# A change to a kernel

A Trainium2 kernel in raw Bass. Each change is traced through the code before it is run; then its result is given, and at the end why.

## The inputs

From the reference program:

~~~python
kernel_name = 'mk_vit_tower_d1_tok_img768_r4_2c705b'
~~~

The reference program's inputs, by name, type and shape:

~~~text
x: float32 [32, 3, 96, 96]
L0_tok_W1: float32 [768, 768]
L0_tok_b1: float32 [768]
L0_tok_W2: float32 [768, 192]
L0_tok_b2: float32 [192]
L0_attn_W_qkv: float32 [192, 4608]
L0_attn_b_qkv: float32 [4608]
L0_attn_W_proj: float32 [1536, 192]
L0_attn_b_proj: float32 [192]
L0_ffn_gate_weight: float32 [16, 192]
L0_ffn_Wg: float32 [16, 768, 192]
L0_ffn_Wu: float32 [16, 768, 192]
L0_ffn_Wd: float32 [16, 192, 768]
L0_ffn_Ws_g: float32 [384, 192]
L0_ffn_Ws_u: float32 [384, 192]
L0_ffn_Ws_d: float32 [192, 384]
~~~

## The kernel

This version passes the check below. Parts that the changes do not touch are left out, as marked.

~~~python
from contextlib import ExitStack
import concourse.bass as bass
import concourse.mybir as mybir
F32 = mybir.dt.float32
F32R = mybir.dt.float32r
BF16 = mybir.dt.bfloat16
U32 = mybir.dt.uint32
ACT = mybir.ActivationFunctionType
ALU = mybir.AluOpType
AX = mybir.AxisListType
IMAGES, SEQ, D = 32, 36, 192
N = IMAGES * SEQ
PATCH = 16
IN_DIM = 3 * PATCH * PATCH
HID = 768
HEADS = 8
QKV = HEADS * D
E, F_EXP, TOP_K, F_SH = 16, 768, 2, 384
CAP = N * TOP_K // E
EPS = 1e-5
G = 288
NG = N // G
T = 96
NT = G // T
KI = IN_DIM // 128
KH = HID // 128
DM, DR = 128, D - 128
PAIR = 72
BP = 4
NB = G // 9 // BP
BW = BP * PAIR
NQK = 24
HC = CAP // 2
KF = F_EXP // 128
KS = F_SH // 128
ROUNDS = CAP // 8
LN_LINKS = 13
QP = 2 * QKV + QKV
WC = 768
NC = QP // WC
ds = bass.ds
def wait(eng, sem, value):
    if not isinstance(value, int) or value > 0:
        eng.wait_ge(sem, value)
class Chain:
    def __init__(self, eng, sem, start=0):
        self.eng, self.sem, self.n, self.off = eng, sem, start, 0
# ... lines 48 to 53 left out
    def end(self):
        assert self.n == self.per, (self.n, self.per)
def in_parts(pe, out, x, w, start, stop, w_stationary=False):
    (xh, xl, xs), (wh, wl, whh, wrl) = x, w
    passes = [(xh, wh), (xl, wh), (xh, wl), (xs, whh), (xs[0:DR], wrl)]
    for n, (a, b) in enumerate(passes):
        a, b = (b, a) if w_stationary else (a, b)
        ins = pe.matmul(out, a, b, start=(start and n == 0), stop=(stop and n == len(passes) - 1))
    return ins
def layer_norm(dve, link, src, ln, turn, s_var, s_std, s_xtok, spare):
    dve.memset(spare, 0.0)
    for t in range(NT):
        dve.bn_stats(ln["stats"][:, t, :], src(t)).then_inc(ln["s_stat"], 1)
# ... lines 67 to 71 left out
    ve, std, rs, rt = ln["ve"], ln["std"], ln["rs"], ln["rt"]
    dve.tensor_scalar(ve[:, :], ln["mv"][:, :, 1], EPS, None, ALU.add).then_inc(s_var, 1)
    dve.wait_ge(s_std, turn + 1)
    link(dve.reciprocal(rs[:, :], std[:, :]))
# ... lines 76 to 80 left out
        ins = dve.tensor_scalar(ln["xtok"][:, t, :], src(t), ln["mv"][:, t, 0:1], rs[:, t:t + 1],
                                ALU.subtract, ALU.mult)
        ins.then_inc(s_xtok, 1)
LN_LINKS = 6
OWNER = "AAAAAAAADADDADDADDADDADD" + "AD"
RING = len(OWNER)
RING_BANKS = [2, 3, 4, 5]
SCORE_BANKS = [2, 3, 0]
NSB = len(SCORE_BANKS)
AHEAD = 2
def owned(who, i):
    return OWNER[:i].count(who)
def vit_moe_kernel(nc, xT, W1, b1, W2, b2, Wqp, bqk, Wv, bv, bp, blocks, gateT, Wgu, Wd, Wsgu, Wsd, out):
    with ExitStack() as ctx:
        def sb(name, shape, dt=F32):
            return ctx.enter_context(nc.sbuf_tensor(name, shape, dt))
        def sem(name):
            return ctx.enter_context(nc.semaphore(name))
        out_rows = out.rearrange("a b c -> (a b) c")
        v_dram = nc.dram_tensor("v_scratch", [N, QKV], F32, kind="Internal").ap()
        x3_dram = nc.dram_tensor("x3_scratch", [N, D], F32, kind="Internal").ap()
        ident = sb("ident", [128, 128])
        h_all = sb("h_all", [T, NG * NT, D])
        x3Tm = sb("x3Tm", [DM, N])
        x3Tr128 = sb("x3Tr", [128, N])
        x3Tr = x3Tr128[0:DR]
# ... lines 107 to 114 left out
        B = [ctx.enter_context(nc.psum_tensor(f"bank{i}", [128, 512], F32)) for i in range(6)]
        ps67 = ctx.enter_context(nc.psum_tensor("bank67", [128, 1024], F32))
        B += [ps67[:, 0:512], ps67[:, 512:1024]]
        tok_ps = ps67[0:T, 0:NT * 256].rearrange("p (t c) -> p t c", t=NT)[:, :, 0:D]
        s_watt = sem("s_watt")
        s_rawm = sem("s_rawm")
        s_rawr = sem("s_rawr")
        s_him = sem("s_him")
        s_hir = sem("s_hir")
# ... lines 124 to 126 left out
        def sb(name, shape, dt=F32):
            return attn.enter_context(nc.sbuf_tensor(name, shape, dt))
# ... lines 129 to 135 left out
        bqks = sb("bqks", [128, NQK])
        bps = sb("bps", [T, D])
        blk = sb("blk", [2, 2 * PAIR])
        with ExitStack() as st:
            def sb(name, shape, dt=F32):
                return st.enter_context(nc.sbuf_tensor(name, shape, dt))
            def sem(name):
                return st.enter_context(nc.semaphore(name))
# ... lines 144 to 157 left out
            vtok = sb("vtok", [128, NT, QKV])
            s_id = sem("s_id")
# ... lines 160 to 167 left out
            s_hsum = sem("s_hsum")
# ... lines 169 to 177 left out
            s_rawv = sem("s_rawv")
            s_vhi = sem("s_vhi")
            s_vlo = sem("s_vlo")
            s_vout = [sem(f"s_vout{t}") for t in range(NT)]
            s_dve = sem("s_dve")
            ln["s_stat"] = sem("s_stat")
            block = st.enter_context(nc.Block())
            @block.sync
            def _(sp):
                def load_x(g, slot):
                    sp.dma_start(xs[:, slot, :, :], xT[g]).then_inc(s_x if g else s_x0, 16)
                def load_raw(c):
                    cs = ds(c * WC, WC)
                    wait(sp, s_spm, c)
                    sp.dma_start(raw[0][:, 0:WC], Wqp[0:DM, cs]).then_inc(s_rawm, 16)
                    wait(sp, s_spr, c)
                    sp.dma_start(raw[1][0:DR, 0:WC], Wqp[DM:D, cs]).then_inc(s_rawr, 16)
                    sp.dma_start(raw[1][DR:128, 0:WC], Wqp[DM:D, cs]).then_inc(s_rawr, 16)
                load_x(0, 0)
                for m in range(KH):
                    sp.dma_start(w1[:, m, :, :], W1[m]).then_inc(s_w1[m], 16)
                sp.dma_start(b1s[:, :], b1).then_inc(s_small, 16)
                sp.dma_start(b2s[:, :], b2.partition_broadcast(T)).then_inc(s_small, 16)
                sp.dma_start(bvs[:, :], bv.partition_broadcast(T)).then_inc(s_small, 16)
                sp.dma_start(w2[:, :, :], W2).then_inc(s_w2v, 16)
                load_x(1, 1)
                sp.dma_start(vtok[:, 0, :], Wv[0:DM, :]).then_inc(s_rawv, 16)
                sp.dma_start(vtok[0:DR, 1, :], Wv[DM:D, :]).then_inc(s_rawv, 16)
                sp.dma_start(vtok[DR:128, 1, :], Wv[DM:D, :]).then_inc(s_rawv, 16)
                load_raw(0)
                sp.wait_ge(s_tok1, KH + 1)
                load_x(2, 0)
                load_raw(1)
                sp.dma_start(bqks[:, :], bqk).then_inc(s_watt, 16)
                sp.dma_start(bps[:, :], bp.partition_broadcast(T)).then_inc(s_watt, 16)
                sp.dma_start(blk[:, :], blocks).then_inc(s_watt, 16)
                def stores(g):
                    for t in range(NT):
                        sp.wait_ge(s_vsb, g * 9 + 3 * t + 3)
                        sp.dma_start(v_dram[ds(g * G + t * T, T), :], vtok[0:T, t, :]).then_inc(s_vout[t], 16)
                stores(0)
                sp.wait_ge(s_tok1, 2 * KH + 1)
                load_x(3, 1)
                load_raw(2)
                load_raw(3)
                stores(1)
                load_raw(4)
                load_raw(5)
                for g in (NG - 2, NG - 1):
                    stores(g)
                for t in range(NT):
                    sp.wait_ge(s_vout[t], 16 * NG)
                sp.wait_ge(s_watt, 3 * 16)
            @block.gpsimd
            def _(pool):
                pool.memset(pspare[:, :], 0.0)
                pool.memset(ident[:, :], 0.0).then_inc(s_id, 1)
                pool.wait_ge(s_id, 1)
                pool.affine_select(out=ident[:, :], in_=ident[:, :], compare_op=ALU.not_equal, fill=1.0, base=0,
                                   pattern=[[-1, 128]], channel_multiplier=1).then_inc(s_id, 1)
                def low_parts(c):
                    cs = ds(c * WC, WC)
                    pool.wait_ge(s_him, c + 1)
                    pool.tensor_tensor(wl[:, cs], raw[0][:, 0:WC], wh[:, cs].bitcast(F32), ALU.subtract).then_inc(s_spm, 1)
                    pool.wait_ge(s_hir, c + 1)
                    pool.tensor_tensor(wrl[:, cs], raw[1][0:DR, 0:WC], whh[0:DR, cs].bitcast(F32),
                                       ALU.subtract).then_inc(s_spr, 1)
                def copies(g):
                    pool.wait_ge(s_x2d, g * 2 + 2)
                    for o, i in ((x2h, x2gh), (x2l, x2gl), (x2s, x2gs)):
                        pool.tensor_copy(o[:, ds(g * G, G)], i[:, :]).then_inc(s_x2T, 1)
                with pool.Fori(0, NG - 1) as g:
                    low_parts(2 * g)
                    copies(g)
                    low_parts(2 * g + 1)
                copies(NG - 1)
# ... lines 254 to 310 left out
            def _(act):
                def hidden(g, m):
                    act.wait_ge(s_tok1, g * KH + m + 1)
                    act.activation(hT[:, m, :], B[m % 2][:, 0:G], ACT.Relu, bias=b1s[:, m:m + 1]).then_inc(s_hT, 1)
                def root(g):
                    act.wait_ge(s_var, g + 1)
                    act.activation(std[:, :], ve[:, :], ACT.Sqrt).then_inc(s_std, 1)
                def turned(g):
                    act.wait_ge(s_x2ps, g + 1)
                    wait(act, s_x2T, g * 3)
                    act.activation(x2gh[:, :], B[2][:, 0:G], ACT.Copy).then_inc(s_x2a, 1)
                    act.activation(x2gs[0:DR, :], B[3][0:DR, 0:G], ACT.Copy).then_inc(s_x2a, 1)
                act.wait_ge(s_small, 48)
                for m in range(KH):
                    hidden(0, m)
                def high_parts(c):
                    cs = ds(c * WC, WC)
                    act.wait_ge(s_rawm, 16 * c + 16)
                    act.activation(wh[:, cs], raw[0][:, 0:WC], ACT.Copy).then_inc(s_him, 1)
                    act.wait_ge(s_rawr, 32 * c + 32)
                    act.activation(whh[:, cs], raw[1][:, 0:WC], ACT.Copy).then_inc(s_hir, 1)
                def turn(g):
                    hidden(g + 1, 0)
                    root(g)
                    for m in range(1, KH):
                        hidden(g + 1, m)
                        if m == 2 and isinstance(g, int):
                            act.wait_ge(s_rawv, 48)
                            act.activation(wvh[:, :], vtok[:, 0, :], ACT.Copy).then_inc(s_vhi, 1)
                            act.activation(wvhh[:, :], vtok[:, 1, :], ACT.Copy).then_inc(s_vhi, 1)
                        if m == 3:
                            high_parts(2 * g)
                    turned(g)
                    high_parts(2 * g + 1)
                turn(0)
                with act.Fori(1, NG - 1) as g:
                    turn(g)
                root(NG - 1)
                turned(NG - 1)
            @block.vector
            def _(dve):
                link = Chain(dve, s_dve)
                dve.wait_ge(s_small, 48)
                def group(g):
                    link.loop(g, LN_LINKS + 1)
                    dve.wait_ge(s_tok2, g + 1)
                    wait(dve, s_x2ps, g)
                    dve.tensor_tensor(hsum[:, :, :], tok_ps, b2s[:, None, :].broadcast_to([T, NT, D]),
                                      ALU.add).then_inc(s_hsum, 1)
                    dve.wait_ge(s_hsum, g + 1)
                    link(dve.tensor_scalar(h_all[:, ds(g * NT, NT), :], hsum[:, :, :], 0.0, None, ALU.max))
                    layer_norm(dve, link, lambda t: h_all[:, ds(g * NT + t, 1), :].rearrange("p a d -> p (a d)"),
                               ln, g, s_var, s_std, s_xtok, spare)
                    if isinstance(g, int):
                        dve.wait_ge(s_vhi, 1)
                        dve.tensor_tensor(wvl[:, :], vtok[:, 0, :], wvh[:, :].bitcast(F32), ALU.subtract).then_inc(s_vlo, 1)
                        dve.wait_ge(s_vhi, 2)
                        dve.tensor_tensor(wvrl[:, :], vtok[0:DR, 1, :], wvhh[0:DR, :].bitcast(F32),
                                          ALU.subtract).then_inc(s_vlo, 1)
                    dve.wait_ge(s_x2a, g * 2 + 1)
                    dve.tensor_tensor(x2gl[:, :], B[2][:, 0:G], x2gh[:, :].bitcast(F32),
                                      ALU.subtract).then_inc(s_x2d, 1)
                    dve.wait_ge(s_x2a, g * 2 + 2)
                    dve.tensor_tensor(x2gs[DR:128, :], B[3][0:DR, 0:G], x2gs[0:DR, :].bitcast(F32),
                                      ALU.subtract).then_inc(s_x2d, 1)
                    for t in range(NT):
                        wait(dve, s_vout[t], g * 16)
                        for c in range(3):
                            i = 3 * t + c
                            cs = slice(c * 512, (c + 1) * 512)
                            dve.wait_ge(s_v, g * 9 + i + 1)
                            dve.tensor_tensor(vtok[0:T, t, cs], B[4 + i % 2][0:T, :], bvs[:, cs],
                                              ALU.add).then_inc(s_vsb, 1)
                    link.end()
                group(0)
                with dve.Fori(1, NG) as g:
                    group(g)
        with ExitStack() as st:
            def sb(name, shape, dt=F32):
                return st.enter_context(nc.sbuf_tensor(name, shape, dt))
            def sem(name):
                return st.enter_context(nc.semaphore(name))
# ... lines 393 to 425 left out
            s_var = sem("s_var2")
            s_std = sem("s_std2")
            s_xtok = sem("s_xtok2")
            s_x3out = sem("s_x3out")
            s_dve = sem("s_dve2")
            ln["s_stat"] = sem("s_stat2")
            block = st.enter_context(nc.Block())
# ... lines 433 to 441 left out
            def _(sp):
                def group(g):
                    wait(sp, s_o, g * NB)
                    sp.dma_start(vp[:, :, :], v_dram[ds(g * G, G), :].rearrange(
                        "(n t) (j d) -> (t j) n d", t=9, j=HEADS)).then_inc(s_vin, 16)
                    sp.wait_ge(s_xtok, g * NT + NT)
                    for t in range(NT):
                        sp.dma_start(x3_dram[ds(g * G + t * T, T), :], xtok[:, t, :]).then_inc(s_x3out, 16)
                group(0)
                with sp.Fori(1, NG) as g:
                    group(g)
                sp.wait_ge(s_x3out, 16 * NT * NG)
            @block.tensor
            def _(pe):
                def ring_free(g, i):
# ... lines 457 to 459 left out
                def x3_turn(g, at):
# ... lines 461 to 468 left out
                    ins.then_inc(s_qk, 1)
                def scores(g, b):
                    if b >= NSB:
                        pe.wait_ge(s_sub, g * NB + b - NSB + 1)
                    for p in range(BP):
                        o = B[SCORE_BANKS[b % NSB]][0:PAIR, p * PAIR:(p + 1) * PAIR]
                        ts = slice((b * BP + p) * 9, (b * BP + p + 1) * 9)
                        pe.matmul(o, blkb[:, 0:PAIR], blkb[:, PAIR:2 * PAIR], start=True, stop=False)
                        pe.matmul(o, qm[:, ts, :].rearrange("p t j -> p (t j)"),
                                  km[:, ts, :].rearrange("p t j -> p (t j)"), start=False, stop=False)
                        ins = pe.matmul(o, qr[:, ts, :].rearrange("p t j -> p (t j)"),
                                        kr[:, ts, :].rearrange("p t j -> p (t j)"), start=False, stop=True)
                    ins.then_inc(s_e, 1)
# ... lines 482 to 499 left out
                def project(g, t, batches, j0, j1):
                    pe.wait_ge(s_ol, 2 * (g * NB + batches))
                    ts = slice(t * T, (t + 1) * T)
                    for j in range(j0, j1):
                        cs = slice(2 * QKV + j * D, 2 * QKV + (j + 1) * D)
                        ins = in_parts(pe, proj_ps[t], (oh[:, ts, j], ol[:, ts, j], os_[:, ts, j]),
                                       (wh[:, cs], wl[:, cs], whh[:, cs], wrl[:, cs]), j == 0, j == HEADS - 1)
                    return ins
                def group(g):
                    first = isinstance(g, int)
                    for i in range(NQK):
                        ring_free(g, i)
                        cs, ts = slice(i * 128, (i + 1) * 128), ds(g * G, G)
                        in_parts(pe, bank(i)[:, 0:G], (x2h[:, ts], x2l[:, ts], x2s[:, ts]),
                                 (wh[:, cs], wl[:, cs], whh[:, cs], wrl[:, cs]), True, True, w_stationary=True).then_inc(s_qk, 1)
                    if not first:
                        x3_turn(g - 1, NQK)
                    last = NQK if first else RING
                    pe.wait_ge(s_qka, evacuated("A", g, last))
                    pe.wait_ge(s_qkd, evacuated("D", g, last))
                    pe.wait_ge(s_vin, g * 16 + 16)
                    for b in range(AHEAD):
                        scores(g, b)
                    for b in range(NB):
                        if b + AHEAD < NB:
                            scores(g, b + AHEAD)
                        if b == NB - 2:
                            wait(pe, s_hsum, g)
                            project(g, 0, 3, 0, HEADS // 2)
                        if b == NB - 1:
                            project(g, 0, 3, HEADS // 2, HEADS)
                        turn_probs(g, b)
                        if b >= 1:
                            weigh(g, b - 1)
                    project(g, 1, 6, 0, HEADS // 2)
                    weigh(g, NB - 1)
                    project(g, 1, 6, HEADS // 2, HEADS)
                    project(g, 2, NB, 0, HEADS).then_inc(s_proj, 1)
                pe.wait_ge(s_watt, 3 * 16)
                pe.wait_ge(s_blk, 1)
                group(0)
                with pe.Fori(1, NG) as g:
                    group(g)
                x3_turn(NG - 1, 0)
            def part(o, b):
                return o[:, b * 36:(b + 1) * 36, :].rearrange("p t j -> p (t j)")
            def ring_item(eng, g, i, evac):
                eng.wait_ge(s_qk, items(g) + i + 1)
                m, r = (qm, qr) if i < NQK // 2 else (km, kr)
                p, w = (i % 12) // 3, i % 3
                wait(eng, s_e, g * NB)
                if w < 2:
                    return evac(m[:, :, 2 * p + w], bank(i)[:, 0:G], bqks[:, i:i + 1])
# ... lines 553 to 555 left out
            def _(act):
                def evac(o, i, bias):
                    return act.activation(o, i, ACT.Identity, bias=bias)
                def root(g):
                    act.wait_ge(s_var, g + 1)
                    act.activation(std[:, :], ve[:, :], ACT.Sqrt).then_inc(s_std, 1)
                def x3_main(g, at):
                    act.wait_ge(s_qk, items(g + 1) + at + 1)
                    act.activation(x3Tm[:, ds(g * G, G)], bank(at)[:, 0:G], ACT.Copy).then_inc(s_qka, 1)
                def exps(g, b):
                    act.wait_ge(s_sub, g * NB + b + 1)
                    act.activation(pr[:, b % 4, :, :], pr[:, b % 4, :, :], ACT.Exp).then_inc(s_exp, 1)
                def output(g, b):
                    act.wait_ge(s_o, g * NB + b + 1)
                    if not isinstance(g, int):
                        act.wait_ge(s_proj, g)
                    act.activation(part(oh, b), B[6][:, 0:BW], ACT.Copy).then_inc(s_oh, 1)
                    act.activation(part(os_, b)[0:DR], B[7][0:DR, 0:BW], ACT.Copy).then_inc(s_oh, 1)
                def group(g):
                    for i in range(NQK):
                        if OWNER[i] == "A":
                            ring_item(act, g, i, evac).then_inc(s_qka, 1)
                        if i == 3 and not isinstance(g, int):
                            root(g - 1)
                    if not isinstance(g, int):
                        x3_main(g - 1, NQK)
                    for b in range(AHEAD):
                        exps(g, b)
                    for b in range(NB):
                        act.wait_ge(s_at, g * NB + b + 1)
                        if not isinstance(g, int) or b >= 2:
                            act.wait_ge(s_o, g * NB + b - 1)
                        act.activation(pt[:, b % 2, :], B[4 + b % 2][0:PAIR, 0:BW], ACT.Copy,
                                       scale=float(D) ** -0.5).then_inc(s_atsb, 1)
                        if b + AHEAD < NB:
                            exps(g, b + AHEAD)
                        if b >= 1:
                            output(g, b - 1)
                    output(g, NB - 1)
                group(0)
                with act.Fori(1, NG) as g:
                    group(g)
                root(NG - 1)
                x3_main(NG - 1, 0)
            @block.gpsimd
            def _(pool):
                with pool.Fori(0, NG) as g:
                    for b in range(NB):
                        pool.wait_ge(s_rec, g * NB + b + 1)
                        pool.tensor_tensor(pr[:, b % 4, :, :], pr[:, b % 4, :, :],
                                           ri[:, b % 4, :].unsqueeze(2).broadcast_to([PAIR, BP, PAIR]),
                                           ALU.mult).then_inc(s_prob, 1)
            @block.vector
            def _(dve):
# ... lines 610 to 612 left out
                def x3_rest(g, at):
                    dve.wait_ge(s_qk, items(g + 1) + at + 2)
                    dve.tensor_copy(x3Tr[:, ds(g * G, G)], bank(at + 1)[0:DR, 0:G]).then_inc(s_qkd, 1)
                def close(g):
                    link.loop(g, LN_LINKS + 1)
                    dve.wait_ge(s_proj, g + 1)
                    if not isinstance(g, int) or g > 0:
                        dve.wait_ge(s_qk, items(g) + RING)
                        dve.wait_ge(s_x3out, g * NT * 16)
                    dve.tensor_tensor(hsum[:, 0:2, :], B[1][0:T, 0:512].rearrange("p (t c) -> p t c", t=2)[:, :, 0:D],
                                      bps[:, None, :].broadcast_to([T, 2, D]), ALU.add)
                    dve.tensor_tensor(hsum[:, 2, :], proj_ps[2], bps[:, :], ALU.add).then_inc(s_hsum, 1)
                    dve.wait_ge(s_hsum, g + 1)
                    hg = h_all[:, ds(g * NT, NT), :]
                    link(dve.tensor_tensor(hg, hg, hsum[:, :, :], ALU.add))
                    layer_norm(dve, link, lambda t: h_all[:, ds(g * NT + t, 1), :].rearrange("p a d -> p (a d)"),
                               ln, g, s_var, s_std, s_xtok, spare)
                    link.end()
                def centre(g, b):
# ... lines 632 to 637 left out
                    dve.tensor_tensor(pr[:, b % 4, :, :], sc,
                                      mx[:, b % 4, :].unsqueeze(2).broadcast_to([PAIR, BP, PAIR]),
                                      ALU.subtract).then_inc(s_sub, 1)
                def sums(g, b):
                    dve.wait_ge(s_exp, g * NB + b + 1)
                    dve.tensor_reduce(sm[:, b % 4, :], pr[:, b % 4, :, :], AX.X, ALU.add).then_inc(s_sum, 1)
                    dve.wait_ge(s_sum, g * NB + b + 1)
                    if not isinstance(g, int) or g > 0 or b >= 4:
                        dve.wait_ge(s_prob, g * NB + b - 3)
                    dve.reciprocal(ri[:, b % 4, :], sm[:, b % 4, :]).then_inc(s_rec, 1)
                def output_low(g, b):
                    dve.wait_ge(s_oh, 2 * (g * NB + b) + 1)
                    dve.tensor_tensor(part(ol, b), B[6][:, 0:BW], part(oh, b).bitcast(F32),
                                      ALU.subtract).then_inc(s_ol, 1)
                    dve.wait_ge(s_oh, 2 * (g * NB + b) + 2)
                    dve.tensor_tensor(part(os_, b)[DR:128], B[7][0:DR, 0:BW],
                                      part(os_, b)[0:DR].bitcast(F32), ALU.subtract).then_inc(s_ol, 1)
                def group(g):
                    for i in range(NQK):
                        if OWNER[i] == "D":
                            ring_item(dve, g, i, evac).then_inc(s_qkd, 1)
                    if not isinstance(g, int) or g > 0:
                        x3_rest(g - 1, NQK)
                    for b in range(AHEAD):
                        centre(g, b)
                        sums(g, b)
                    for b in range(NB):
                        if b + AHEAD < NB:
                            centre(g, b + AHEAD)
                            sums(g, b + AHEAD)
                        if b >= 1:
                            output_low(g, b - 1)
                    output_low(g, NB - 1)
                dve.tensor_copy(blkb[:, :], blk[:, :]).then_inc(s_blk, 1)
                group(0)
                close(0)
                group(1)
                with dve.Fori(2, NG) as g:
                    close(g - 1)
                    group(g)
                close(NG - 1)
                x3_rest(NG - 1, 0)
        attn.close()
        with ExitStack() as st:
            def sb(name, shape, dt=F32):
                return st.enter_context(nc.sbuf_tensor(name, shape, dt))
            def sem(name):
                return st.enter_context(nc.semaphore(name))
            gm = sb("gm", [DM, E])
            gr = sb("gr", [DR, E])
            wsm = sb("wsm", [DM, 2 * F_SH])
            wsr = sb("wsr", [DR, 2 * F_SH])
            wsd = sb("wsd", [128, KS, D])
            sgate = sb("sgate", [128, 2, G])
            sup = sb("sup", [128, 2, G])
            sa = sb("sa", [128, KS, G])
            ysh = sb("ysh", [T, NT, D])
            sc = sb("sc", [E, N])
            tops = sb("tops", [E, CAP])
            topi = sb("topi", [E, CAP], U32)
            topf = sb("topf", [E, CAP])
            idx = sb("idx", [HC, 2, E], U32)
            scr = sb("scr", [HC, 2, E])
# ... lines 701 to 709 left out
            aT = [sb(f"aT{u}", [128, KF, CAP]) for u in range(2)]
            ys = [sb(f"ys{u}", [HC, 2, D]) for u in range(2)]
            s_ws = sem("s_ws")
            s_rps = sem("s_rps")
            s_sc = sem("s_sc")
            s_top = sem("s_top")
            s_topT = sem("s_topT")
            s_idx = sem("s_idx")
            s_sg = sem("s_sg")
            s_sga = sem("s_sga")
            s_sa = sem("s_sa")
# ... lines 721 to 740 left out
            ITEMS = KF // 2
            @block.sync
            def _(sp):
                sp.dma_start(gm[:, :], gateT[0:DM, :]).then_inc(s_ws, 16)
                sp.dma_start(gr[:, :], gateT[DM:D, :]).then_inc(s_ws, 16)
                sp.dma_start(wsm[:, :], Wsgu[0:DM, :]).then_inc(s_ws, 16)
                sp.dma_start(wsr[:, :], Wsgu[DM:D, :]).then_inc(s_ws, 16)
                sp.dma_start(wsd[:, :, :], Wsd).then_inc(s_ws, 16)
                def load_gu(e, u):
                    sp.dma_start(wgm[u][:, :], Wgu[ds(e, 1), 0:DM, :].rearrange("a p f -> (a p) f")).then_inc(s_wgu[u], 16)
                    sp.dma_start(wgr[u][:, :], Wgu[ds(e, 1), DM:D, :].rearrange("a p f -> (a p) f")).then_inc(s_wgu[u], 16)
                def load_d(e, u):
                    sp.dma_start(wd[u][:, :, :], Wd[ds(e, 1)].rearrange("a p k d -> (a p) k d")).then_inc(s_wd[u], 16)
                for e in range(2):
                    load_gu(e, e)
                    load_d(e, e)
                with sp.Fori(0, NG) as g:
                    sp.wait_ge(s_ysh, g + 1)
                    for t in range(NT):
                        sp.dma_start(out_rows[ds(g * G + t * T, T), :], ysh[:, t, :]).then_inc(s_init, 16)
                with sp.Fori(1, E // 2) as i:
                    for u in range(2):
                        e = 2 * i + u
                        sp.wait_ge(s_gu, (e - 2) * ITEMS + ITEMS)
                        load_gu(e, u)
                        sp.wait_ge(s_y, e - 1)
                        load_d(e, u)
            @block.tensor
            def _(pe):
                pe.wait_ge(s_ws, 5 * 16)
                for c in range(3):
                    cs = slice(c * 384, (c + 1) * 384)
                    pe.matmul(B[5 + c][0:E, 0:384], gm[:, :], x3Tm[:, cs], start=True, stop=False)
                    ins = pe.matmul(B[5 + c][0:E, 0:384], gr[:, :], x3Tr[:, cs], start=False, stop=True)
                ins.then_inc(s_rps, 1)
                def shared(g):
                    xm, xr = x3Tm[:, ds(g * G, G)], x3Tr[:, ds(g * G, G)]
                    for m in range(KS):
                        wait(pe, s_sga, g * KS + m)
                        for w in range(2):
                            o = B[w][:, 0:G]
                            fs = slice(w * F_SH + m * 128, w * F_SH + (m + 1) * 128)
                            pe.matmul(o, wsm[:, fs], xm, start=True, stop=False)
                            ins = pe.matmul(o, wsr[:, fs], xr, start=False, stop=True)
                        ins.then_inc(s_sg, 1)
                    pe.wait_ge(s_sa, g * KS + KS)
                    wait(pe, s_sda, g * NT)
                    for t in range(NT):
                        for k in range(KS):
                            ins = pe.matmul(B[2 + t][0:T, 0:D], sa[:, k, t * T:(t + 1) * T], wsd[:, k, :],
                                            start=(k == 0), stop=(k == KS - 1))
                    ins.then_inc(s_sd, 1)
                shared(0)
                with pe.Fori(1, NG) as g:
                    shared(g)
                pe.wait_ge(s_top, 3 * ROUNDS + 1)
                pe.wait_ge(s_sc, 3)
                for n in range(2):
                    for h in range(2):
                        src = (topf, tops)[n]
# ... lines 801 to 804 left out
                def turn_tokens(i, u):
                    e = 2 * i + u
                    pe.wait_ge(s_gath[u], 32 * i + 32)
                    wait(pe, s_xga, e)
                    wait(pe, s_xgd, e)
                    for h in range(2):
                        pe.transpose(B[5][:, h * HC:(h + 1) * HC], xg[u][:, h, 0:DM], ident[0:HC, 0:HC])
# ... lines 812 to 856 left out
                down(E // 2 - 1, 1)
            @block.scalar
            def _(act):
                act.wait_ge(s_rps, 1)
                for c in range(3):
                    act.activation(sc[:, c * 384:(c + 1) * 384], B[5 + c][0:E, 0:384], ACT.Sigmoid).then_inc(s_sc, 1)
                def shared(g):
                    for m in range(KS):
                        i = g * KS + m
                        act.wait_ge(s_sg, i + 1)
                        wait(act, s_sa, i)
                        act.activation(sgate[:, 0, :], B[0][:, 0:G], ACT.Silu)
                        act.activation(sup[:, 0, :], B[1][:, 0:G], ACT.Copy).then_inc(s_sga, 1)
                    act.wait_ge(s_sd, g + 1)
                    wait(act, s_init, g * NT * 16)
                    wait(act, s_ysh, g)
                    for t in range(NT):
                        act.activation(ysh[:, t, :], B[2 + t][0:T, 0:D], ACT.Copy).then_inc(s_sda, 1)
                shared(0)
                with act.Fori(1, NG) as g:
                    shared(g)
                def tokens_main(e, u):
                    act.wait_ge(s_xgt, e + 1)
                    act.activation(xgm[u][:, :], B[5][:, 0:CAP], ACT.Copy).then_inc(s_xga, 1)
                def silu(e, u, n):
                    r = (ITEMS * u + n) % 2
                    act.wait_ge(s_gu, e * ITEMS + n + 1)
                    act.activation(sl[:, r, :, :], B[r][:, 0:2 * CAP].rearrange("p (m c) -> p m c", m=2),
                                   ACT.Silu).then_inc(s_silu, 1)
                def turn(i, u):
                    e = 2 * i + u
                    silu(e, u, 0)
                    silu(e, u, 1)
                    if not isinstance(e, int) or e < E - 1:
                        tokens_main(e + 1, 1 - u)
                    silu(e, u, 2)
                tokens_main(0, 0)
                with act.Fori(0, E // 2 - 1) as i:
                    turn(i, 0)
                    turn(i, 1)
                turn(E // 2 - 1, 0)
                turn(E // 2 - 1, 1)
            @block.gpsimd
            def _(pool):
                def shared(g):
                    for m in range(KS):
                        pool.wait_ge(s_sga, g * KS + m + 1)
                        wait(pool, s_sd, g)
                        pool.tensor_tensor(sa[:, m, :], sgate[:, 0, :], sup[:, 0, :], ALU.mult).then_inc(s_sa, 1)
                    pool.wait_ge(s_sda, g * NT + NT)
                    pool.tensor_tensor(ysh[:, :, :], ysh[:, :, :], h_all[:, ds(g * NT, NT), :],
                                       ALU.add).then_inc(s_ysh, 1)
                shared(0)
                with pool.Fori(1, NG) as g:
                    shared(g)
                pool.wait_ge(s_idx, 2)
                def carry_wait(n):
                    wait(pool, s_carry, n)
                    pool.tensor_tensor(pspare[:, 0:1], pspare[:, 1:2], pspare[:, 1:2], ALU.mult).then_inc(s_carry, 1)
                def gather(e, u, n):
                    if not isinstance(e, int) or e >= 2:
                        pool.wait_ge(s_xgt, e - 1)
                    pool.tensor_copy(idg[:, u, :], idx[:, :, ds(e, 1)].rearrange("p h a -> p (h a)")).then_inc(s_idg, 1)
                    pool.wait_ge(s_idg, e + 1)
                    carry_wait(n)
                    for h in range(2):
                        pool.indirect_dma_start(xg[u][:, h, :], None, x3_dram,
                                                bass.IndirectOffsetOnAxis(ap=idg[:, u, h:h + 1], axis=0)
                                                ).then_inc(s_gath[u], 16)
                def scatter(e, u, n):
                    pool.wait_ge(s_ys, 2 * e + 2)
                    wait(pool, s_scat, e * 32)
                    pool.tensor_copy(ids[:, u, :], idx[:, :, ds(e, 1)].rearrange("p h a -> p (h a)")).then_inc(s_ids, 1)
                    pool.wait_ge(s_ids, e + 1)
                    carry_wait(n)
                    for h in range(2):
                        pool.indirect_dma_start(out_rows, bass.IndirectOffsetOnAxis(ap=ids[:, u, h:h + 1], axis=0),
                                                ys[u][:, h, :], None, compute_op=ALU.add).then_inc(s_scat, 16)
                gather(0, 0, 0)
                gather(1, 1, 1)
                gather(2, 0, 2)
                pool.wait_ge(s_init, NG * NT * 16)
                scatter(0, 0, 3)
                gather(3, 1, 4)
                with pool.Fori(1, E // 2 - 1) as i:
                    scatter(2 * i - 1, 1, 4 * i + 1)
                    gather(2 * i + 2, 0, 4 * i + 2)
                    scatter(2 * i, 0, 4 * i + 3)
                    gather(2 * i + 3, 1, 4 * i + 4)
                for e in range(E - 3, E):
                    scatter(e, e % 2, E + e)
                pool.wait_ge(s_scat, E * 32)
            @block.vector
            def _(dve):
                dve.wait_ge(s_sc, 3)
                for r in range(ROUNDS):
                    rs8 = slice(8 * r, 8 * r + 8)
                    dve.max(tops[:, rs8], sc[:, :]).then_inc(s_top, 1)
                    dve.wait_ge(s_top, 3 * r + 1)
                    dve.max_index(topi[:, rs8], tops[:, rs8], sc[:, :]).then_inc(s_top, 1)
                    dve.wait_ge(s_top, 3 * r + 2)
                    dve.match_replace(sc[:, :], tops[:, rs8], sc[:, :], -1.0).then_inc(s_top, 1)
                    dve.wait_ge(s_top, 3 * r + 3)
                dve.tensor_copy(topf[:, :], topi[:, :]).then_inc(s_top, 1)
                dve.wait_ge(s_topT, 1)
                dve.tensor_copy(idx[:, :, :], B[5][0:HC, 0:2 * E].rearrange("p (h e) -> p h e", h=2)).then_inc(s_idx, 1)
                dve.tensor_copy(scr[:, :, :], B[5][0:HC, 2 * E:4 * E].rearrange("p (h e) -> p h e", h=2)).then_inc(s_idx, 1)
                dve.wait_ge(s_idx, 2)
                def tokens_rest(e, u):
                    dve.wait_ge(s_xgt, e + 1)
                    dve.tensor_copy(xgr[u][:, :], B[4][0:DR, 0:CAP]).then_inc(s_xgd, 1)
                def product(e, u, n):
                    r = (ITEMS * u + n) % 2
                    dve.wait_ge(s_silu, e * ITEMS + n + 1)
                    dve.tensor_tensor(aT[u][:, 2 * n:2 * n + 2, :],
                                      B[2 + r][:, 0:2 * CAP].rearrange("p (m c) -> p m c", m=2),
                                      sl[:, r, :, :], ALU.mult).then_inc(s_act, 1)
                def weighted(e, u):
                    dve.wait_ge(s_y, e + 1)
                    if not isinstance(e, int) or e >= 2:
                        dve.wait_ge(s_scat, 32 * (e - 1))
                    for h in range(2):
                        dve.tensor_scalar(ys[u][:, h, :], B[6 + u][0:HC, h * 256:h * 256 + D],
                                          scr[:, h, ds(e, 1)], None, ALU.mult).then_inc(s_ys, 1)
                def turn(i, u):
                    e = 2 * i + u
                    product(e, u, 0)
                    if not isinstance(e, int) or e > 0:
                        weighted(e - 1, 1 - u)
                    product(e, u, 1)
                    if not isinstance(e, int) or e < E - 1:
                        tokens_rest(e + 1, 1 - u)
                    product(e, u, 2)
                tokens_rest(0, 0)
                turn(0, 0)
                turn(0, 1)
                with dve.Fori(1, E // 2 - 1) as i:
                    turn(i, 0)
                    turn(i, 1)
                turn(E // 2 - 1, 0)
                turn(E // 2 - 1, 1)
                weighted(E - 1, 1)
def kernel(**inputs):
# ... lines 1000 to 1035 left out
    for name, v in arrays.items():
        v = _np.ascontiguousarray(v)
        feed[f"in_{name}"] = v
        args.append(nc.dram_tensor(f"in_{name}", v.shape, _mybir.dt.from_np(v.dtype), kind="ExternalInput").ap())
    args.append(nc.dram_tensor("out_0", (IMAGES, SEQ, D), _mybir.dt.float32, kind="ExternalOutput").ap())
# ... lines 1041 to 1044 left out
~~~

## The check

Each version is built for the chip and then run in the instruction-level simulator with its race detector on. The run must end, and the outputs must be finite and agree with the reference within bounds. A version can fail by a data race, a semaphore race, a deadlock, NaN or inf, wrong values, a read of memory that it has not written, or a refusal by the build. The simulator fills memory that was never written with NaN and refuses most reads of bytes that still belong to an earlier tile.

## Change 1, to the kernel above

~~~diff
--- before.py
+++ after.py
@@ -38,6 +38,7 @@
 QP = 2 * QKV + QKV
 WC = 768
 NC = QP // WC
+NA = N // 2
 ds = bass.ds
 def wait(eng, sem, value):
     if not isinstance(value, int) or value > 0:
@@ -60,6 +61,20 @@
         a, b = (b, a) if w_stationary else (a, b)
         ins = pe.matmul(out, a, b, start=(start and n == 0), stop=(stop and n == len(passes) - 1))
     return ins
+class Pick:
+    def __init__(self, dve, scores, tops, topi, s_top):
+        self.dve, self.scores, self.tops, self.topi, self.s_top, self.n = dve, scores, tops, topi, s_top, 0
+    def rounds(self, count):
+        dve = self.dve
+        for r in range(self.n, self.n + count):
+            rs8 = slice(8 * r, 8 * r + 8)
+            dve.max(self.tops[:, rs8], self.scores).then_inc(self.s_top, 1)
+            dve.wait_ge(self.s_top, 3 * r + 1)
+            dve.max_index(self.topi[:, rs8], self.tops[:, rs8], self.scores).then_inc(self.s_top, 1)
+            dve.wait_ge(self.s_top, 3 * r + 2)
+            dve.match_replace(self.scores, self.tops[:, rs8], self.scores, -1.0).then_inc(self.s_top, 1)
+            dve.wait_ge(self.s_top, 3 * r + 3)
+        self.n += count
 def layer_norm(dve, link, src, ln, turn, s_var, s_std, s_xtok, spare):
     dve.memset(spare, 0.0)
     for t in range(NT):
@@ -87,6 +102,8 @@
 RING_BANKS = [2, 3, 4, 5]
 SCORE_BANKS = [2, 3, 0]
 NSB = len(SCORE_BANKS)
+PICKS_2 = [0, 0, 1, 1, 1, 1, 1, 2]
+PICKS_3 = [1, 1, 1, 1, 1, 1, 1, 0]
 AHEAD = 2
 def owned(who, i):
     return OWNER[:i].count(who)
@@ -116,7 +133,17 @@
         ps67 = ctx.enter_context(nc.psum_tensor("bank67", [128, 1024], F32))
         B += [ps67[:, 0:512], ps67[:, 512:1024]]
         tok_ps = ps67[0:T, 0:NT * 256].rearrange("p (t c) -> p t c", t=NT)[:, :, 0:D]
+        gm = sb("gm", [DM, E])
+        gr = sb("gr", [DR, 128])
+        sel = x3Tr128[DR:DR + E]
+        scA = sel[:, 0:NA]
+        topsA, topiA = sel[:, N - 2 * CAP:N - CAP], sel[:, N - CAP:N].bitcast(U32)
         s_watt = sem("s_watt")
+        s_vout = [sem(f"s_vout{t}") for t in range(NT)]
+        s_x3out = sem("s_x3out")
+        s_rps = sem("s_rps")
+        s_sc = sem("s_sc")
+        s_topA = sem("s_topA")
         s_rawm = sem("s_rawm")
         s_rawr = sem("s_rawr")
         s_him = sem("s_him")
@@ -136,6 +163,9 @@
         bqks = sb("bqks", [128, NQK])
         bps = sb("bps", [T, D])
         blk = sb("blk", [2, 2 * PAIR])
+        def logits(pe, out, ts):
+            pe.matmul(out, gr[:, :], x3Tr[:, ts], start=True, stop=False)
+            return pe.matmul(out[0:E], gm[:, :], x3Tm[:, ts], start=False, stop=True)
         with ExitStack() as st:
             def sb(name, shape, dt=F32):
                 return st.enter_context(nc.sbuf_tensor(name, shape, dt))
@@ -178,7 +208,6 @@
             s_rawv = sem("s_rawv")
             s_vhi = sem("s_vhi")
             s_vlo = sem("s_vlo")
-            s_vout = [sem(f"s_vout{t}") for t in range(NT)]
             s_dve = sem("s_dve")
             ln["s_stat"] = sem("s_stat")
             block = st.enter_context(nc.Block())
@@ -211,6 +240,9 @@
                 sp.dma_start(bqks[:, :], bqk).then_inc(s_watt, 16)
                 sp.dma_start(bps[:, :], bp.partition_broadcast(T)).then_inc(s_watt, 16)
                 sp.dma_start(blk[:, :], blocks).then_inc(s_watt, 16)
+                sp.dma_start(gm[:, :], gateT[0:DM, :]).then_inc(s_watt, 16)
+                sp.wait_ge(s_id, 1)
+                sp.dma_start(gr[:, 0:E], gateT[DM:D, :]).then_inc(s_watt, 16)
                 def stores(g):
                     for t in range(NT):
                         sp.wait_ge(s_vsb, g * 9 + 3 * t + 3)
@@ -225,12 +257,11 @@
                 load_raw(5)
                 for g in (NG - 2, NG - 1):
                     stores(g)
-                for t in range(NT):
-                    sp.wait_ge(s_vout[t], 16 * NG)
-                sp.wait_ge(s_watt, 3 * 16)
+                sp.wait_ge(s_watt, 5 * 16)
             @block.gpsimd
             def _(pool):
                 pool.memset(pspare[:, :], 0.0)
+                pool.memset(gr[:, :], 0.0)
                 pool.memset(ident[:, :], 0.0).then_inc(s_id, 1)
                 pool.wait_ge(s_id, 1)
                 pool.affine_select(out=ident[:, :], in_=ident[:, :], compare_op=ALU.not_equal, fill=1.0, base=0,
@@ -426,7 +457,6 @@
             s_var = sem("s_var2")
             s_std = sem("s_std2")
             s_xtok = sem("s_xtok2")
-            s_x3out = sem("s_x3out")
             s_dve = sem("s_dve2")
             ln["s_stat"] = sem("s_stat2")
             block = st.enter_context(nc.Block())
@@ -447,10 +477,11 @@
                     sp.wait_ge(s_xtok, g * NT + NT)
                     for t in range(NT):
                         sp.dma_start(x3_dram[ds(g * G + t * T, T), :], xtok[:, t, :]).then_inc(s_x3out, 16)
+                for t in range(NT):
+                    sp.wait_ge(s_vout[t], 16 * NG)
                 group(0)
                 with sp.Fori(1, NG) as g:
                     group(g)
-                sp.wait_ge(s_x3out, 16 * NT * NG)
             @block.tensor
             def _(pe):
                 def ring_free(g, i):
@@ -521,10 +552,15 @@
                     for b in range(AHEAD):
                         scores(g, b)
                     for b in range(NB):
+                        if b == 1 and not first:
+                            pe.wait_ge(s_hsum, g)
                         if b + AHEAD < NB:
                             scores(g, b + AHEAD)
+                        if b == 1 and not first:
+                            logits(pe, B[1][:, 0:G], ds((g - 1) * G, G)).then_inc(s_rps, 1)
                         if b == NB - 2:
-                            wait(pe, s_hsum, g)
+                            if not first:
+                                pe.wait_ge(s_sc, g)
                             project(g, 0, 3, 0, HEADS // 2)
                         if b == NB - 1:
                             project(g, 0, 3, HEADS // 2, HEADS)
@@ -535,7 +571,7 @@
                     weigh(g, NB - 1)
                     project(g, 1, 6, HEADS // 2, HEADS)
                     project(g, 2, NB, 0, HEADS).then_inc(s_proj, 1)
-                pe.wait_ge(s_watt, 3 * 16)
+                pe.wait_ge(s_watt, 5 * 16)
                 pe.wait_ge(s_blk, 1)
                 group(0)
                 with pe.Fori(1, NG) as g:
@@ -591,6 +627,9 @@
                             exps(g, b + AHEAD)
                         if b >= 1:
                             output(g, b - 1)
+                        if b == 1 and not isinstance(g, int):
+                            act.wait_ge(s_rps, g)
+                            act.activation(sel[:, ds((g - 1) * G, G)], B[1][0:E, 0:G], ACT.Sigmoid).then_inc(s_sc, 1)
                     output(g, NB - 1)
                 group(0)
                 with act.Fori(1, NG) as g:
@@ -652,7 +691,7 @@
                     dve.wait_ge(s_oh, 2 * (g * NB + b) + 2)
                     dve.tensor_tensor(part(os_, b)[DR:128], B[7][0:DR, 0:BW],
                                       part(os_, b)[0:DR].bitcast(F32), ALU.subtract).then_inc(s_ol, 1)
-                def group(g):
+                def group(g, picks):
                     for i in range(NQK):
                         if OWNER[i] == "D":
                             ring_item(dve, g, i, evac).then_inc(s_qkd, 1)
@@ -667,24 +706,24 @@
                             sums(g, b + AHEAD)
                         if b >= 1:
                             output_low(g, b - 1)
+                        if picks[b]:
+                            dve.wait_ge(s_sc, 2)
+                            first_picks.rounds(picks[b])
                     output_low(g, NB - 1)
                 dve.tensor_copy(blkb[:, :], blk[:, :]).then_inc(s_blk, 1)
-                group(0)
-                close(0)
-                group(1)
-                with dve.Fori(2, NG) as g:
-                    close(g - 1)
-                    group(g)
-                close(NG - 1)
+                first_picks = Pick(dve, scA, topsA, topiA, s_topA)
+                rounds = [[0] * NB, [0] * NB, PICKS_2, PICKS_3]
+                for g in range(NG):
+                    group(g, rounds[g])
+                    close(g)
                 x3_rest(NG - 1, 0)
+                first_picks.rounds(ROUNDS - first_picks.n)
         attn.close()
         with ExitStack() as st:
             def sb(name, shape, dt=F32):
                 return st.enter_context(nc.sbuf_tensor(name, shape, dt))
             def sem(name):
                 return st.enter_context(nc.semaphore(name))
-            gm = sb("gm", [DM, E])
-            gr = sb("gr", [DR, E])
             wsm = sb("wsm", [DM, 2 * F_SH])
             wsr = sb("wsr", [DR, 2 * F_SH])
             wsd = sb("wsd", [128, KS, D])
@@ -692,9 +731,13 @@
             sup = sb("sup", [128, 2, G])
             sa = sb("sa", [128, KS, G])
             ysh = sb("ysh", [T, NT, D])
-            sc = sb("sc", [E, N])
+            second = sb("second", [DR + E, NA + 2 * CAP])[DR:]
+            scB, topsB, topiB = second[:, 0:NA], second[:, NA:NA + CAP], second[:, NA + CAP:].bitcast(U32)
+            idA = sb("idA", [DR + E, CAP])[DR:]
+            idB = sb("idB", [DR + E, CAP])[DR:]
+            isB = sb("isB", [DR + E, CAP])[DR:]
+            diff = sb("diff", [DR + E, CAP])[DR:]
             tops = sb("tops", [E, CAP])
-            topi = sb("topi", [E, CAP], U32)
             topf = sb("topf", [E, CAP])
             idx = sb("idx", [HC, 2, E], U32)
             scr = sb("scr", [HC, 2, E])
@@ -710,10 +753,9 @@
             aT = [sb(f"aT{u}", [128, KF, CAP]) for u in range(2)]
             ys = [sb(f"ys{u}", [HC, 2, D]) for u in range(2)]
             s_ws = sem("s_ws")
-            s_rps = sem("s_rps")
-            s_sc = sem("s_sc")
             s_top = sem("s_top")
             s_topT = sem("s_topT")
+            s_pick = sem("s_pick")
             s_idx = sem("s_idx")
             s_sg = sem("s_sg")
             s_sga = sem("s_sga")
@@ -741,8 +783,6 @@
             ITEMS = KF // 2
             @block.sync
             def _(sp):
-                sp.dma_start(gm[:, :], gateT[0:DM, :]).then_inc(s_ws, 16)
-                sp.dma_start(gr[:, :], gateT[DM:D, :]).then_inc(s_ws, 16)
                 sp.dma_start(wsm[:, :], Wsgu[0:DM, :]).then_inc(s_ws, 16)
                 sp.dma_start(wsr[:, :], Wsgu[DM:D, :]).then_inc(s_ws, 16)
                 sp.dma_start(wsd[:, :, :], Wsd).then_inc(s_ws, 16)
@@ -767,12 +807,8 @@
                         load_d(e, u)
             @block.tensor
             def _(pe):
-                pe.wait_ge(s_ws, 5 * 16)
-                for c in range(3):
-                    cs = slice(c * 384, (c + 1) * 384)
-                    pe.matmul(B[5 + c][0:E, 0:384], gm[:, :], x3Tm[:, cs], start=True, stop=False)
-                    ins = pe.matmul(B[5 + c][0:E, 0:384], gr[:, :], x3Tr[:, cs], start=False, stop=True)
-                ins.then_inc(s_rps, 1)
+                logits(pe, B[5][:, 0:G], slice(N - G, N)).then_inc(s_rps, 1)
+                pe.wait_ge(s_ws, 3 * 16)
                 def shared(g):
                     xm, xr = x3Tm[:, ds(g * G, G)], x3Tr[:, ds(g * G, G)]
                     for m in range(KS):
@@ -793,8 +829,7 @@
                 shared(0)
                 with pe.Fori(1, NG) as g:
                     shared(g)
-                pe.wait_ge(s_top, 3 * ROUNDS + 1)
-                pe.wait_ge(s_sc, 3)
+                pe.wait_ge(s_pick, 6)
                 for n in range(2):
                     for h in range(2):
                         src = (topf, tops)[n]
@@ -857,9 +892,9 @@
                 down(E // 2 - 1, 1)
             @block.scalar
             def _(act):
-                act.wait_ge(s_rps, 1)
-                for c in range(3):
-                    act.activation(sc[:, c * 384:(c + 1) * 384], B[5 + c][0:E, 0:384], ACT.Sigmoid).then_inc(s_sc, 1)
+                act.activation(scB[:, 0:G], sel[:, N // 2:N // 2 + G], ACT.Copy).then_inc(s_sc, 1)
+                act.wait_ge(s_rps, NG)
+                act.activation(scB[:, G:2 * G], B[5][0:E, 0:G], ACT.Sigmoid).then_inc(s_sc, 1)
                 def shared(g):
                     for m in range(KS):
                         i = g * KS + m
@@ -932,6 +967,7 @@
                     for h in range(2):
                         pool.indirect_dma_start(out_rows, bass.IndirectOffsetOnAxis(ap=ids[:, u, h:h + 1], axis=0),
                                                 ys[u][:, h, :], None, compute_op=ALU.add).then_inc(s_scat, 16)
+                pool.wait_ge(s_x3out, 16 * NT * NG)
                 gather(0, 0, 0)
                 gather(1, 1, 1)
                 gather(2, 0, 2)
@@ -948,16 +984,19 @@
                 pool.wait_ge(s_scat, E * 32)
             @block.vector
             def _(dve):
-                dve.wait_ge(s_sc, 3)
-                for r in range(ROUNDS):
-                    rs8 = slice(8 * r, 8 * r + 8)
-                    dve.max(tops[:, rs8], sc[:, :]).then_inc(s_top, 1)
-                    dve.wait_ge(s_top, 3 * r + 1)
-                    dve.max_index(topi[:, rs8], tops[:, rs8], sc[:, :]).then_inc(s_top, 1)
-                    dve.wait_ge(s_top, 3 * r + 2)
-                    dve.match_replace(sc[:, :], tops[:, rs8], sc[:, :], -1.0).then_inc(s_top, 1)
-                    dve.wait_ge(s_top, 3 * r + 3)
-                dve.tensor_copy(topf[:, :], topi[:, :]).then_inc(s_top, 1)
+                dve.wait_ge(s_sc, NG + 1)
+                Pick(dve, scB, topsB, topiB, s_top).rounds(ROUNDS)
+                rev = slice(None, None, -1)
+                dve.tensor_copy(idA, topiA)
+                dve.tensor_copy(idB, topiB).then_inc(s_pick, 1)
+                dve.tensor_tensor(isB, topsB[:, rev], topsA, ALU.is_gt).then_inc(s_pick, 1)
+                dve.tensor_tensor(tops[:, :], topsA, topsB[:, rev], ALU.max).then_inc(s_pick, 1)
+                dve.wait_ge(s_pick, 3)
+                dve.scalar_tensor_tensor(diff, idB[:, rev], float(NA), idA, ALU.add, ALU.subtract).then_inc(s_pick, 1)
+                dve.wait_ge(s_pick, 4)
+                dve.tensor_tensor(diff, diff, isB, ALU.mult).then_inc(s_pick, 1)
+                dve.wait_ge(s_pick, 5)
+                dve.tensor_tensor(topf[:, :], diff, idA, ALU.add).then_inc(s_pick, 1)
                 dve.wait_ge(s_topT, 1)
                 dve.tensor_copy(idx[:, :, :], B[5][0:HC, 0:2 * E].rearrange("p (h e) -> p h e", h=2)).then_inc(s_idx, 1)
                 dve.tensor_copy(scr[:, :, :], B[5][0:HC, 2 * E:4 * E].rearrange("p (h e) -> p h e", h=2)).then_inc(s_idx, 1)
~~~

### Trace

1. The diff, hunk by hunk.
- New `NA = 576`, the class `Pick`, and the lists `PICKS_2` and `PICKS_3`.
- Outer scope gains `gm`, `gr` (now [64,128]), `sel = x3Tr128[64:80]` with views `scA`, `topsA`, `topiA`, and the semaphores `s_vout`, `s_x3out`, `s_rps`, `s_sc`, `s_topA`.
- `logits` is a helper on PE.
- First block: two gate loads are added, `s_watt` ends at 80, the `s_vout` waits leave, and a Pool memset of `gr` appears.
- Attention block: the `s_vout` waits enter on SP and the final `s_x3out` wait leaves. PE puts logits in bank 1, ACT applies a sigmoid into `sel`, and DVE runs picks and is unrolled over g.
- Last block: new tensors at partitions 64 to 79, logits of group 3 in bank 5, a second pick, a merge over `s_pick`, and the `s_x3out` wait on Pool.

2. Columns of `sel`. N=1152, CAP=144, G=288. `scA` is 0:576, `topsA` is 864:1008 and `topiA` is 1008:1152. The sigmoid at g=1,2,3 writes 0:288, 288:576 and 576:864. Group 3 goes to `scB[:, G:2 * G]` instead, so nothing collides with the tops. While DVE picks in `scA` during g=3, ACT writes 576:864, which is disjoint.

3. Who else uses rows 64 to 127 of `x3Tr128`? Lines 107 to 114 are left out and may alias them. In the printed attention block the writes to that tensor go through `x3Tr`, rows 0:64. A compute use confined to the first block would be finished by the block boundary. No printed line conflicts.

4. Gate weights. `pool.memset(gr[:, :], 0.0)` is followed by the `ident` memset that increments `s_id`. SP waits for 1 and then loads `gr[:, 0:E]`. Could that load overtake the zeroing? By the Trainium skill, each Q7 core takes up the next instruction only after finishing its own share; `ident` covers all 128 partitions, so its completion covers the four cores holding `gr`. Increments on `s_watt` are 5 × 16 = 80, and both SP and PE wait for the total. No intermediate value is printed as a wait.

5. Logits in bank 1. The old projection there is read by DVE in `close(g-1)`, whose second add increments `s_hsum` to g. PE at b=1 now has `pe.wait_ge(s_hsum, g)` before writing `B[1][:, 0:G]`. ACT reads after `act.wait_ge(s_rps, g)`. The next writer, `project(g, 0, ...)` at b=6, has `pe.wait_ge(s_sc, g)`. This closes both the overwrite and the bank collision. The removed `wait(pe, s_hsum, g)` is subsumed by the earlier one, and for g=0 it was a wait for 0.

6. Accumulation. The first matmul has start=True over 128 partitions and 288 columns. The second adds over `out[0:E]`. K is 64 then 128, the operands are fp32, and M is 128 then 16. The zero padding in `gr` makes the extra rows written zeros. By the Trainium skill the start flag clears the whole bank in the quadrants written. Projection restarts with j=0 as start. The sum is right.

7. Do the operands of those logits exist? PE waits `evacuated("A", g, last)` and `evacuated("D", g, last)` with last=RING=26, and the last two owners "AD" are the x3 items. `evacuated` itself is left out, but its arguments already covered these items. `x3_main` and `x3_rest` write exactly columns (g-1)*288.

8. Deadlock test, g=2. DVE waits `s_sc` for 2 after b=2. ACT gives it at its b=1, needing `s_at` 18, `s_sub` for batch 3, `s_o` 17 and `s_rps` 2. DVE has by then done centre and sums for 0 to 4 and output_low for 0 and 1. PE at b=1 needs `s_sub` 17 for scores of batch 3. All of it precedes the DVE wait. For PE at b=6, the last PE work that ACT's sigmoid at b=1 needs is `weigh(g, 0)`, issued at PE's b=1. Neither loop closes on itself.

9. DVE unrolled: group(0), close(0), group(1), close(1), group(2), close(2), group(3), close(3) is the same order as before. The guards `not isinstance(g, int) or g > 0` already treat integers above 0 correctly. `link.loop` partly lies in omitted lines, yet close(3) already passed it an integer.

10. Pick counts: PICKS_2 sums to 7 and PICKS_3 to 7; ROUNDS is 18, so 4 remain at the end. `s_topA` climbs to 54; each step waits for its predecessor (3r+1, 3r+2, 3r+3). The `max_index` inputs both start at partition 64, hence the same quadrant.

11. Removed `s_vout` waits. Can the last stores still read `vtok` while attention tensors reuse the bytes? `vp` is loaded after the moved waits, and everything after `s_vin` (scores, probabilities, outputs) is ordered behind them. Before that only the q/k evacuations and `blkb` write. `vtok` is the last tensor named in the first block's stack before its semaphores, after weights and inputs. Whether `qm` to `kr` or `blkb` reach that high depends on lines 144 to 157 and 393 to 425, which are left out. This stays a real risk, not a shown fault.

12. Removed `s_x3out` wait. `gather` reads `x3_dram`; `pool.wait_ge(s_x3out, 16 * NT * NG)` = 192 = 4 × 3 × 16 precedes it. `xtok`'s storage is in omitted lines, so its reuse by last-block tensors cannot be tested. The semaphore now outlives the block.

13. Last block counts. `s_ws` has three loads, 48. `s_rps` reaches 3 in attention and 4 with group 3. `s_sc` goes 3, 4 (copy), 5 (sigmoid); DVE waits for NG+1 = 5. PE's later writes to bank 5 wait for `s_pick` 6, which lies behind that DVE wait and so behind ACT's read.

14. Merge. Two descending lists of 144: the maxima of A[i] and B[143-i] are the top 144 of the union. B's index is idB+576, matching `scB` as groups 2 and 3. The id is idA + (idB+576-idA)*isB, in fp32 well below 2^24. On a tie the value equals A's and isB=0. Waits 3, 4, 5 order the chain. The unsignalled `idA` copy precedes the `idB` copy on a FIFO queue. `topf` and `tops` sit at partition 0, as the transposes expect.

15. Legality. Inputs at partition 64 with output at 0, and PSUM rows 0:16 to SBUF rows 64:80, are aligned starts. `x2gs[DR:128, :]` from `B[3][0:DR]` shows such a shift on DVE. The Trainium skill names step -1 as a Vector access step. `second` and the ids cost about 5.8 KB in a block that frees the attention weights; outer growth is roughly 0.6 KB.

16. Weighing. No fault was found in the printed lines. The riskiest new access is the logits write into bank 1, closed by `pe.wait_ge(s_hsum, g)` and `pe.wait_ge(s_sc, g)`. The remaining doubt is the deferred `s_vout` wait over reused SBUF, which would be a data race. The forecast is that the version passes.

Verdict before the run: it passes the check (chance of passing: 72 in 100).

### Result

The version read memory that it had not written, or went out of bounds.

~~~text
RuntimeError: Attempt to read data for sbuf tensor vtok (id: 45) accessed memory that's potentially conflicting with
  - blkb (line 421, 
~~~

## Why change 1 failed

Another version passed the same check. Against the failing version:

~~~diff
--- before.py
+++ after.py
@@ -133,7 +133,7 @@
         ps67 = ctx.enter_context(nc.psum_tensor("bank67", [128, 1024], F32))
         B += [ps67[:, 0:512], ps67[:, 512:1024]]
         tok_ps = ps67[0:T, 0:NT * 256].rearrange("p (t c) -> p t c", t=NT)[:, :, 0:D]
-        gm = sb("gm", [DM, E])
+        gm = sb("gm", [DM, 128])
         gr = sb("gr", [DR, 128])
         sel = x3Tr128[DR:DR + E]
         scA = sel[:, 0:NA]
@@ -164,8 +164,8 @@
         bps = sb("bps", [T, D])
         blk = sb("blk", [2, 2 * PAIR])
         def logits(pe, out, ts):
-            pe.matmul(out, gr[:, :], x3Tr[:, ts], start=True, stop=False)
-            return pe.matmul(out[0:E], gm[:, :], x3Tm[:, ts], start=False, stop=True)
+            pe.matmul(out, gm[:, :], x3Tm[:, ts], start=True, stop=False)
+            return pe.matmul(out, gr[:, :], x3Tr[:, ts], start=False, stop=True)
         with ExitStack() as st:
             def sb(name, shape, dt=F32):
                 return st.enter_context(nc.sbuf_tensor(name, shape, dt))
@@ -240,8 +240,8 @@
                 sp.dma_start(bqks[:, :], bqk).then_inc(s_watt, 16)
                 sp.dma_start(bps[:, :], bp.partition_broadcast(T)).then_inc(s_watt, 16)
                 sp.dma_start(blk[:, :], blocks).then_inc(s_watt, 16)
-                sp.dma_start(gm[:, :], gateT[0:DM, :]).then_inc(s_watt, 16)
                 sp.wait_ge(s_id, 1)
+                sp.dma_start(gm[:, 0:E], gateT[0:DM, :]).then_inc(s_watt, 16)
                 sp.dma_start(gr[:, 0:E], gateT[DM:D, :]).then_inc(s_watt, 16)
                 def stores(g):
                     for t in range(NT):
@@ -257,10 +257,13 @@
                 load_raw(5)
                 for g in (NG - 2, NG - 1):
                     stores(g)
+                for t in range(NT):
+                    sp.wait_ge(s_vout[t], 16 * NG)
                 sp.wait_ge(s_watt, 5 * 16)
             @block.gpsimd
             def _(pool):
                 pool.memset(pspare[:, :], 0.0)
+                pool.memset(gm[:, :], 0.0)
                 pool.memset(gr[:, :], 0.0)
                 pool.memset(ident[:, :], 0.0).then_inc(s_id, 1)
                 pool.wait_ge(s_id, 1)
@@ -477,8 +480,6 @@
                     sp.wait_ge(s_xtok, g * NT + NT)
                     for t in range(NT):
                         sp.dma_start(x3_dram[ds(g * G + t * T, T), :], xtok[:, t, :]).then_inc(s_x3out, 16)
-                for t in range(NT):
-                    sp.wait_ge(s_vout[t], 16 * NG)
                 group(0)
                 with sp.Fori(1, NG) as g:
                     group(g)
~~~

The fault is an SBUF lifetime that ends while a DMA still reads it. `stores(NG - 1)` issues `sp.dma_start(v_dram[...], vtok[0:T, t, :]).then_inc(s_vout[t], 16)`. The change deletes `sp.wait_ge(s_vout[t], 16 * NG)`, a wait for 64, from the end of the first block. SP then meets only `s_watt`, which says nothing about the stores. DVE's `wait(dve, s_vout[t], g * 16)` reaches 48 at g=3, so it covers all stores but the last.

`vtok` belongs to that block's `ExitStack`, so its bytes are reused. DVE's first printed instruction in the next block is `dve.tensor_copy(blkb[:, :], blk[:, :])`, with no wait printed before it. The moved waits stand on SP alone and hold neither DVE nor `blkb`. The message names `vtok` and `blkb`; that the reader is the last group's store is likely.

Hunk 4 restores the waits before the block ends and hunk 5 removes the late copy, which cures the ordering. The rule comes from the code's allocation scopes and from the Trainium skill on DMA completion: data has landed only at the full increment. Where the bytes overlap, a chip could store `blkb` values as V. That was not run.

The trace in hindsight. Step 11 found the place and then let it go. It noted that "only the q/k evacuations and `blkb` write" before the `s_vin` chain, but called this "a real risk, not a shown fault" because the addresses are in omitted lines. It thus assumed that no overlap was the likely case.

The printed code already showed the unsafe shape: `vtok` is entered on `st`, which closes, and a new `st` allocates the next tensors. The last store has no wait of 64 on any engine other than SP, and SP's wait stands in the next block. The `blkb` copy is DVE's first printed instruction there, issued ahead of `group(0)`. Step 16 named this doubt but still forecast a pass. In the passing kernel the `s_vout` waits stood at the end of SP's stream in the first block. The other counts recounted here hold: 54 on `s_topA`, 192 on `s_x3out`, 7, 7 and 4 rounds.

To carry over. When a change moves a DMA completion wait past the end of the scope that owns the DMA's SBUF source, list the first writes of every engine in the next scope. A wait on the issuing engine there does not hold the other engines off the reused bytes.
